# A change to a kernel

A Trainium2 kernel in Tile for eight cores. Each change is traced through the code before it is run; then its result is given, and at the end why.

## The inputs

From the reference program:

~~~python
kernel_name = 'mk_xattn_ffn_d1_seqx_r8_c1fb85'
~~~

The reference program's inputs, by name, type and shape, before any split over the cores:

~~~text
x: bfloat16 [32, 64, 128]
ctx_768: bfloat16 [32, 64, 96]
L0_xattn_Wq: bfloat16 [128, 128]
L0_xattn_Wk: bfloat16 [128, 96]
L0_xattn_Wv: bfloat16 [128, 96]
L0_xattn_Wo: bfloat16 [128, 128]
L0_ffn_Wr: bfloat16 [128, 8]
L0_ffn_W1: bfloat16 [8, 128, 512]
L0_ffn_b1: bfloat16 [8, 512]
L0_ffn_W2: bfloat16 [8, 512, 128]
L0_ffn_b2: bfloat16 [8, 128]
~~~

## The kernel

This version passes the check below.

~~~python
import numpy as np
import ml_dtypes
import concourse.bass as bass
from concourse import mybir
BF = mybir.dt.bfloat16
F16 = mybir.dt.float16
F32 = mybir.dt.float32
I32 = mybir.dt.int32
ALU = mybir.AluOpType
ACTF = mybir.ActivationFunctionType
AX = mybir.AxisListType
ET = mybir.EngineType
ROWS = ("core_a", "core_b", "hbm")
E, F, D, H, DK, CAP = 8, 512, 128, 16, 8, 64
SLOTS = E * CAP
STEP = 128
SCALE = float(DK) ** -0.5
SAFE = 1e25
def input_shard_spec():
    return {"x": (ROWS, None, None), "ctx_768": (ROWS, None, None)}
def _consts():
    upper = np.triu(np.ones((128, 128)), 1)
    base = np.tile(np.arange(8) * STEP, (128, 1))
    expand = np.zeros((128, SLOTS))
    for e in range(E):
        expand[e::32, e * CAP : (e + 1) * CAP] = 1
    root = (128 * 1e-5) ** 0.5
    eps = np.full((128, 1), float(ml_dtypes.bfloat16(root / 128)))
    eps[0] += root - eps.sum()
    return np.concatenate([upper, base, expand, eps], 1).astype(ml_dtypes.bfloat16)
def _scalars():
    p = np.arange(128)
    mask = np.stack([(p % 32 // 8 == j) for j in range(4)], 1)
    key = np.stack([STEP * (2 * ch + p // 64) + p % 64 for ch in range(4)], 1)
    e = np.arange(8)
    weight = np.tile(np.concatenate([STEP * e, STEP * (7 - e)]), (128, 1))
    misc = np.stack([p < 64, p >= 64, 64 + p % 64, STEP * p], 1)
    return np.concatenate([mask, key, weight, misc], 1).astype(np.float32)
def kernel(tc, ins, outs):
    nc = tc.nc
    x, ctx, out = ins["x"], ins["ctx_768"], outs[0]
    Wq, Wk, Wv, Wo = (ins["L0_xattn_W" + n] for n in "qkvo")
    Wr, W1, b1, W2, b2 = (ins["L0_ffn_" + n] for n in ("Wr", "W1", "b1", "W2", "b2"))
    V, A, T, G = nc.vector, nc.scalar, nc.tensor, nc.gpsimd
    cst_d = nc.inline_tensor(_consts(), name="cst")
    cf_d = nc.inline_tensor(_scalars(), name="cf")
    with (
        tc.sbuf_pool(name="sb", bufs=1) as sb,
        tc.psum_pool(name="ps", bufs=1) as ps,
        tc.manual_schedule(engines={ET.PE, ET.Activation, ET.DVE, ET.Pool}),
    ):
        def S(shape, dt=BF, name=None):
            return sb.tile(shape, dt, name=name, tag=name)
        banks = [ps.tile([128, 512], F32, name=f"bank{i}", tag=f"bank{i}") for i in range(8)]
        def P(bank, off, shape, name=None):
            n = int(np.prod(shape[1:]))
            v = banks[bank][0 : shape[0], off // 4 : off // 4 + n]
            dims = "abcd"[: len(shape) - 1]
            if len(shape) > 2:
                v = v.rearrange(f"p ({' '.join(dims)}) -> p {' '.join(dims)}", **dict(zip(dims, shape[1:])))
            return v
        def transpose(dst, src, rows=None):
            T.matmul(dst, lhsT=src, rhs=eye[:], start=True, stop=True)
        nc.scalar.preload_act_table_set("natural_log_exp_and_others")
        ct = S([128, 2, 96], BF, "ct")
        eye = S([128, 128], BF, "eye")
        G.memset(eye[:], 0.0)
        G.affine_select(out=eye[:], in_=eye[:], compare_op=ALU.not_equal, fill=1.0, base=0, pattern=[[-1, 128]],
                        channel_multiplier=1)
        xt = S([128, 2, 128], BF, "xt")
        nc.sync.dma_start(out=xt[:], in_=x[:, :, :].flatten_outer_dims().rearrange("(p t) d -> p t d", p=128))
        nc.sync.dma_start(out=ct[:], in_=ctx[:, :, :].flatten_outer_dims().rearrange("(p t) d -> p t d", p=128))
        wq, wk, wv, wo = S([128, 128], BF, "wq"), S([128, 96], BF, "wk"), S([128, 96], BF, "wv"), S([128, 128], BF, "wo")
        wr = S([128, 8], BF, "wr")
        for t, w in ((wk, Wk), (wq, Wq), (wv, Wv), (wo, Wo), (wr, Wr)):
            nc.sync.dma_start(out=t[:], in_=w[:, :])
        w1 = S([128, E, F], BF, "w1")
        nc.sync.dma_start(out=w1[:], in_=W1[:, :, :].rearrange("e d f -> d e f"))
        b1t = S([128, F], BF, "b1t")
        for c in range(4):
            nc.sync.dma_start(out=b1t[32 * c : 32 * c + 8, :], in_=b1[:, :])
        b2t = S([40, D], BF, "b2t")
        for c in range(2):
            nc.sync.dma_start(out=b2t[32 * c : 32 * c + 8, :], in_=b2[:, :])
        w2 = S([128, E, 4, D], BF, "w2")
        nc.sync.dma_start(out=w2[:], in_=W2[:, :, :].rearrange("e (p c) d -> p e c d", c=4))
        cf = S([128, 28], F32, "cf")
        G.dma_start(out=cf[:], in_=cf_d[:, :])
        cst = S([128, 128 + 8 + SLOTS + 1], BF, "cst")
        G.dma_start(out=cst[:], in_=cst_d[:, :])
        epsc = cst[:, 136 + SLOTS : 137 + SLOTS]
        upper, base, expand = cst[:, 0:128], cst[:, 128:136], cst[:, 136 : 136 + SLOTS]
        mask, slotid, weight, misc = cf[:, 0:4], cf[:, 4:8], cf[:, 8:24], cf[:, 24:28]
        iota = S([128, E, CAP], F16, "iota")
        G.iota(iota[:], pattern=[[STEP, E], [1, CAP]], base=0, channel_multiplier=0, allow_small_or_imprecise_dtypes=True)
        ones = S([128, 128], BF, "ones")
        V.memset(ones[:], 1.0)
        eps = S([128, 1], F32, "eps")
        V.memset(eps[:], 1e-5)
        vaug = S([128, 2, H, 2, 9], BF, "vaug")
        V.memset(vaug[:], 0.0)
        for b2_ in range(2):
            V.memset(vaug[64 * b2_ : 64 * b2_ + 64, :, :, b2_, 8:9], 1.0)
        ic = S([128, 2, 128], BF, "ic")
        V.tensor_scalar(out=ic[:, 1], in0=eye[:], scalar1=-1.0 / 128, scalar2=None, op0=ALU.add)
        V.tensor_copy(out=ic[:, 0], in_=eye[:])
        cen = ic[:, 1]
        every = S([128, 8, 2, 128], BF, "every")
        mine = S([128, 2, 128], BF, "mine")
        def warm(n, bank, cols=64, off=0):
            for _ in range(n):
                T.matmul(banks[bank][:, off : off + cols], lhsT=ones[:], rhs=ones[:, 0:cols], start=True, stop=True)
        def warm64(n, bank, cols=128, off=256):
            for _ in range(n):
                for k in range(2):
                    T.matmul(banks[bank][64 * k : 64 * k + 64, off : off + cols], lhsT=ones[:, 0:64], rhs=ones[:, 0:cols],
                             start=True, stop=True, tile_position=(0, 64 * k))
        xTp, cTp = P(0, 0, [128, 2, 128]), P(1, 0, [96, 2, 128])
        wkTp, wqTp, wvTp = P(2, 0, [96, 128]), P(3, 0, [128, 128]), P(7, 1024, [96, 128])
        xcp, kp, qp, rbc, vp = P(0, 0, [128, 2, 128]), P(4, 0, [128, 256]), P(5, 0, [128, 256]), P(6, 0, [128, 256]), P(7, 0, [128, 2, 128])
        sp = [P(g, 0, [128, 2, 4, 64]) for g in range(4)]
        xT = S([128, 2, 128], BF, "xT")
        xc = S([128, 4, 2, 32], BF, "xc")
        cT = S([96, 4, 2, 32], BF, "cT")
        wqT, wkT, wvT = S([128, 128], BF, "wqT"), S([96, 128], BF, "wkT"), S([96, 128], BF, "wvT")
        kT = S([128, 256], BF, "kT")
        km = S([128, 4, 256], BF, "km")
        rb = S([128, 256], BF, "rb")
        qT = S([128, 256], BF, "qT")
        st = S([128, 2, 6], F32, "st")
        mv = S([128, 2, 2], F32, "mv")
        rstd = S([128, 2], F32, "rstd")
        rstd16 = S([128, 2], BF, "rstd16")
        PT = S([128, 4, 2, 4, 64], BF, "PT")
        warm(33, 7)
        for t in range(2):
            V.bn_stats(out=st[:, t, :], in_=xt[:, t, :])
            transpose(xTp[:, t, :], xt[:, t, :])
        for t in range(2):
            V.bn_aggr(out=mv[:, t, :], in_=st[:, t, :])
        A.copy(out=xT[:], in_=xTp[:])
        warm(4, 7)
        for t in range(2):
            transpose(cTp[:, t, :], ct[:, t, :])
        A.activation(out=rstd[:], in_=mv[:, :, 1], func=ACTF.Ln, bias=eps[:])
        A.activation(out=rstd16[:], in_=rstd[:], func=ACTF.Exp, scale=-0.5)
        A.copy(out=cT[:], in_=cTp[:].rearrange("d t (b q) -> d b t q", b=4))
        warm(1, 7)
        transpose(wkTp[:], wk[:])
        T.matmul(xcp[:].rearrange("d t k -> d (t k)"), lhsT=cen, rhs=xT[:].rearrange("d t k -> d (t k)"), start=True, stop=True)
        V.tensor_copy(out=wkT[:], in_=wkTp[:])
        transpose(wqTp[:], wq[:])
        A.copy(out=xc[:], in_=xcp[:].rearrange("d t (b q) -> d b t q", b=4))
        V.tensor_copy(out=wqT[:], in_=wqTp[:])
        for t in range(2):
            T.matmul(rbc[:].rearrange("d (b t q) -> d t b q", b=4, t=2)[:, t], lhsT=rstd16[:, t : t + 1].to_broadcast([128, 128]),
                     rhs=eye[:].rearrange("k (b q) -> k b q", b=4), start=True, stop=True)
        V.tensor_copy(out=rb[:], in_=rbc[:])
        T.matmul(kp[:], lhsT=wkT[:], rhs=cT[:].rearrange("d b t q -> d (b t q)"), start=True, stop=True)
        warm(1, 7)
        T.matmul(qp[:], lhsT=wqT[:], rhs=xc[:].rearrange("d b t q -> d (b t q)"), start=True, stop=True)
        transpose(wvTp[:], wv[:])
        A.copy(out=kT[:], in_=kp[:])
        V.tensor_tensor(out=qT[:], in0=qp[:], in1=rb[:], op=ALU.mult)
        A.activation(out=km[:, 2, :], in_=kp[:], func=ACTF.Copy, scale=mask[:, 2:3])
        G.tensor_tensor(out=km[:, 3, :], in0=kT[:], in1=mask[:, 3:4].to_broadcast([128, 256]), op=ALU.mult)
        for j in range(2):
            V.tensor_scalar(out=km[:, j, :], in0=kT[:], scalar1=mask[:, j : j + 1], scalar2=None, op0=ALU.mult)
        A.copy(out=wvT[:], in_=wvTp[:])
        warm(11, 0)
        eye16 = S([128, 128], F16, "eye16")
        G.tensor_copy(out=eye16[:], in_=eye[:])
        for j in (2, 0, 3, 1):
            for bp in range(2):
                for b2_ in range(2):
                    cs = slice(128 * bp + 64 * b2_, 128 * bp + 64 * b2_ + 64)
                    for g in range(4):
                        r = slice(32 * g, 32 * g + 32)
                        T.matmul(sp[g][64 * b2_ : 64 * b2_ + 64, bp, j], lhsT=km[r, j, cs], rhs=qT[r, cs],
                                 start=True, stop=True, tile_position=(32 * g, 64 * b2_))
        for p in range(2):
            T.matmul(vp[:, p, :], lhsT=cT[:, 2 * p : 2 * p + 2].rearrange("d b t q -> d (b t q)"), rhs=wvT[:],
                     start=True, stop=True)
        for g in range(4):
            A.activation(out=PT[:, g], in_=sp[g], func=ACTF.Exp, scale=SCALE)
        for b2_ in range(2):
            r = slice(64 * b2_, 64 * b2_ + 64)
            V.tensor_copy(out=vaug[r, :, :, b2_, 0:8], in_=vp[r].rearrange("k b (h d) -> k b h d", h=H))
        warm64(4, 5)
        woP, rp, wop = P(6, 0, [128, 256]), P(6, 1024, [128, 8]), P(7, 0, [128, 8])
        T.matmul(woP[:], lhsT=wo[:], rhs=ic[:].rearrange("k a o -> k (a o)"), start=True, stop=True)
        T.matmul(rp, lhsT=cen, rhs=wr[:], start=True, stop=True)
        wrh = S([128, 2, 8], BF, "wrh")
        V.tensor_copy(out=wrh[:, 0, :], in_=rp)
        V.tensor_tensor(out=wrh[:, 1, :], in0=rp, in1=wrh[:, 0, :], op=ALU.subtract)
        wox = S([128, 256], BF, "wox")
        V.tensor_copy(out=wox[:], in_=woP[:])
        wowr = S([128, 8], BF, "wowr")
        po = [P(b, 0, [128, n, 2, 9]) for b, n in ((4, 8), (5, 4), (6, 4))]
        oTp = [P(2 + i, 0, [128, 128]) for i in range(2)]
        o = S([128, 2, H, 8], BF, "o")
        rden = S([128, H, 2], F32, "rden")
        cum, lg = P(7, 0, [128, 2, 8]), P(0, 0, [128, 2, 8])
        x1c = [P(1, 0, [128, 129]), P(4, 0, [128, 129])]
        def acc(out, lhsT, rhs, start, stop=False, pos=None):
            kw = {} if pos is None else {"tile_position": pos}
            T.matmul(out, lhsT=lhsT, rhs=rhs, start=start, stop=stop, skip_group_check=True, **kw)
        def o_transpose(hh):
            for b2_ in range(2):
                T.matmul(oTp[b2_][64 * hh : 64 * hh + 64], lhsT=o[:, b2_, 8 * hh : 8 * hh + 8].rearrange("q h d -> q (h d)"),
                         rhs=eye[:], start=True, stop=True, tile_position=(0, 64 * hh))
        def pv(g):
            p = po[max(0, g - 1)]
            for j in range(4):
                h = 4 * g + j
                for bp in range(2):
                    T.matmul(p[64 * bp : 64 * bp + 64, h % (8 if g < 2 else 4)].rearrange("q b d -> q (b d)"), lhsT=PT[:, g, bp, j, :],
                             rhs=vaug[:, bp, h].rearrange("k b d -> k (b d)"), start=True, stop=True,
                             tile_position=(0, 64 * bp))
        def normalise(h0, h1):
            hs, p = slice(h0, h1), po[max(0, h0 // 4 - 1)]
            V.reciprocal(out=rden[:, hs], in_=p[:, :, :, 8])
            V.tensor_tensor(out=o[:, :, hs].rearrange("q b h d -> q h b d"), in0=p[:, :, :, 0:8],
                            in1=rden[:, hs].unsqueeze(3).to_broadcast([128, h1 - h0, 2, 8]), op=ALU.mult)
        pv(0)
        pv(1)
        normalise(0, 8)
        warm64(7, 5)
        pv(2)
        normalise(8, 12)
        T.matmul(wop, lhsT=wo[:], rhs=wrh[:, 0, :], start=True, stop=False)
        T.matmul(wop, lhsT=wo[:], rhs=wrh[:, 1, :], start=False, stop=True)
        pv(3)
        normalise(12, 16)
        V.tensor_copy(out=wowr[:], in_=wop)
        o_transpose(0)
        warm64(10, 2)
        o_transpose(1)
        for t in range(2):
            acc(lg[:, t, :], xT[:, t, :], wrh[:, 0, :], t == 0)
            acc(lg[:, t, :], xT[:, t, :], wrh[:, 1, :], False)
        for t in range(2):
            acc(x1c[t][:, 0:128], xT[:, t, :], ic[:, 1], True)
            acc(x1c[t][:, 128:129], ones[:], epsc, False)
            acc(cum[:, t, :], eye[:], base, t == 0)
        bad = S([128, 32], BF, "bad")
        rok = S([128, 2, 32], F32, "rok")
        rd = rden[:].rearrange("p h b -> p (h b)")
        G.tensor_scalar(out=rok[:, 0], in0=rd, scalar1=1.0 / SAFE, scalar2=-512.0, op0=ALU.is_ge, op1=ALU.mult)
        G.tensor_scalar(out=rok[:, 1], in0=rd, scalar1=SAFE, scalar2=None, op0=ALU.is_le)
        G.tensor_tensor(out=rok[:, 0], in0=rok[:, 0], in1=rok[:, 1], op=ALU.mult)
        G.tensor_scalar(out=bad[:, 0:32], in0=rok[:, 0], scalar1=512.0, scalar2=None, op0=ALU.add)
        oT = S([128, 2, 2, 2, 32], BF, "oT")
        def o_evac():
            for b2_, cp in ((0, A.copy), (1, V.tensor_copy)):
                cp(out=oT[:, :, :, b2_, :].rearrange("i t b q -> i b t q"),
                   in_=oTp[b2_].rearrange("i (b t q) -> i b t q", b=2, t=2))
        o_evac()
        def oTt(t):
            return oT[:, t].rearrange("i b c q -> i (b c q)")
        for t in range(2):
            acc(lg[:, t, :], oTt(t), wowr[:], False, True)
        for t in range(2):
            acc(x1c[t][:, 0:128], oTt(t), wox[:, 128:256], False, True)
        yp = P(6, 0, [128, 2, 128])
        for t in range(2):
            acc(yp[:, t], xT[:, t, :], ic[:, 0], t == 0)
            acc(yp[:, t], oTt(t), wox[:, 0:128], False)
        warm(8, 5, 128, 256)
        mx = S([128, 2], F32, "mx")
        V.tensor_reduce(out=mx[:], in_=lg[:], axis=AX.X, op=ALU.max)
        oh = S([128, 2, 8], BF, "oh")
        V.tensor_tensor(out=oh[:], in0=lg[:], in1=mx[:].unsqueeze(2).to_broadcast([128, 2, 8]), op=ALU.is_equal)
        cnt = P(6, 1024, [128, 8])
        for t in range(2):
            acc(cnt, ones[:], oh[:, t, :], False, t == 1)
        acc(P(6, 1056, [128, 32]), ones[:], bad[:], False, True)
        acc(cum[:, 0, :], upper, oh[:, 0, :], False, True)
        acc(cum[:, 1, :], ones[:], oh[:, 0, :], False)
        acc(cum[:, 1, :], upper, oh[:, 1, :], False, True)
        dlt = S([128, 2, 8], F32, "dlt")
        V.tensor_tensor(out=dlt[:], in0=lg[:], in1=mx[:].unsqueeze(2).to_broadcast([128, 2, 8]), op=ALU.subtract)
        ssq = S([128, 2], F32, "ssq")
        sqs = S([128, 2, 129], BF, "sqs")
        xl = S([128, 2, 128], BF, "xl")
        key = S([128, 2], F32, "key")
        scr = S([128, 2, 8], F32, "scr")
        rstd2 = S([128, 2], F32, "rstd2")
        for t in range(2):
            A.activation(out=sqs[:, t], in_=x1c[t], func=ACTF.Square, scale=128.0 ** -0.5, accum_out=ssq[:, t : t + 1])
        A.activation(out=rstd2[:], in_=ssq[:], func=ACTF.Ln)
        A.activation(out=rstd2[:], in_=rstd2[:], func=ACTF.Exp, scale=-0.5)
        for t in range(2):
            V.tensor_copy(out=xl[:, t], in_=x1c[t][:, 0:128])
        nc.scalar.preload_act_table_set("gelu_and_others")
        ovw = S([128, 2, 8], F32, "ovw")
        ovi = S([128, 2], I32, "ovi")
        vb = S([128, 2], F32, "vb")
        same = S([128, 1], F32, "same")
        def rank(t):
            V.scalar_tensor_tensor(out=scr[:, t], in0=cum[:, t], scalar=1.0, in1=oh[:, t], op0=ALU.mult, op1=ALU.mult,
                                   accum_out=key[:, t : t + 1])
        V.scalar_tensor_tensor(out=ovw[:], in0=cnt.unsqueeze(1).to_broadcast([128, 2, 8]), scalar=float(CAP),
                               in1=weight.rearrange("p (k e) -> p k e", k=2), op0=ALU.is_gt, op1=ALU.mult)
        rank(0)
        rank(1)
        V.tensor_reduce(out=ovi[:], in_=ovw[:], axis=AX.X, op=ALU.max)
        w1o, w2o = S([128, 2, F], BF, "w1o"), S([128, 2, 4, D], BF, "w2o")
        _, eid = nc.values_load_multi_w_load_instructions(ovi[0:1, 0:2], engines=[ET.SP], min_val=0, max_val=7 * STEP,
                                                          skip_runtime_bounds_check_because="a maximum of weights 0..7*STEP")
        row = [eid[0], 7 * STEP - eid[1]]
        for k in range(2):
            nc.sync.dma_start(out=w1o[:, k, :], in_=W1[:, :, :].rearrange("e d f -> (e d) f")[bass.ds(row[k], 128), :])
        for k in range(2):
            nc.sync.dma_start(out=w2o[:, k].rearrange("p c d -> p (c d)"),
                              in_=W2[:, :, :].rearrange("e (p c) d -> (e p) (c d)", c=4)[bass.ds(row[k], 128), :])
        pm = S([128, 2, SLOTS], BF, "pm")
        cut = [slice(0, 320), slice(320, 512)]
        gp = [P(4, 0, [128, 320]), P(5, 0, [128, 192])]
        xs = S([128, SLOTS], BF, "xs")
        h = S([128, 4, SLOTS], BF, "h")
        b1v = b1t[:].rearrange("e (p c) -> e c p", c=4)
        w1v = w1[:].rearrange("d e (p c) -> d e c p", c=4)
        hp = [P(c, 0, [128, SLOTS]) for c in range(4)]
        for c in range(4):
            T.matmul(hp[c], lhsT=b1v[32 * c : 32 * c + 8, c, :], rhs=expand[32 * c : 32 * c + 8, :], start=True, stop=False,
                     tile_position=(32 * c, 0))
        warm(4, 5, 128, 256)
        keyp = P(7, 1024, [128, 2, 128])
        key16 = S([128, 2], F16, "key16")
        G.tensor_copy(out=key16[:], in_=key[:])
        G.tensor_tensor(out=dlt[:], in0=dlt[:], in1=rstd2[:].unsqueeze(2).to_broadcast([128, 2, 8]), op=ALU.mult)
        for t in range(2):
            acc(keyp[:, t], key16[:, t : t + 1].to_broadcast([128, 128]), eye16[:], False, True)
        ind = S([8, 2], BF, "ind")
        expo = S([8, 128], BF, "expo")
        dio = S([128, 2, CAP], F16, "dio")
        pmo = S([128, 2, 2, CAP], BF, "pmo")
        keyo = S([128, 1], F32, "keyo")
        keyt = S([128, 2], F32, "keyt")
        th = S([128, 2, 8], F32, "th")
        t1 = S([128, 2, 8], F32, "t1")
        sm = S([128, 2], F32, "sm")
        keyb = S([128, 2, 128], F16, "keyb")
        for t in range(2):
            V.tensor_scalar(out=pm[:, t, :], in0=iota[:].rearrange("p e s -> p (e s)"), scalar1=key[:, t : t + 1],
                            scalar2=rstd2[:, t : t + 1], op0=ALU.is_equal, op1=ALU.mult)
            for i in range(2):
                T.matmul(gp[i], lhsT=xl[:, t, :], rhs=pm[:, t, cut[i]], start=(t == 0), stop=(t == 1))
        vd = S([128, 2], F32, "vd")
        hpo = P(7, 0, [128, 4, 128])
        V.tensor_copy(out=keyb[:], in_=keyp)
        G.tensor_copy(out=vb[:, 0:1], in_=ovi[:, 0:1])
        G.tensor_scalar(out=vb[:, 1:2], in0=ovi[:, 1:2], scalar1=-1.0, scalar2=float(7 * STEP), op0=ALU.mult, op1=ALU.add)
        G.tensor_scalar(out=ind[:], in0=vb[0:8], scalar1=misc[0:8, 3:4], scalar2=None, op0=ALU.is_equal)
        A.activation(out=th[:], in_=dlt[:], func=ACTF.Tanh, scale=0.5)
        G.tensor_copy(out=expo[:].rearrange("p (k s) -> p k s", k=2), in_=ind[:].unsqueeze(2).to_broadcast([8, 2, CAP]))
        G.tensor_scalar(out=t1[:], in0=th[:], scalar1=-1.0, scalar2=1.0, op0=ALU.mult, op1=ALU.add)
        V.scalar_tensor_tensor(out=dio[:], in0=iota[:, 0:1, :].to_broadcast([128, 2, CAP]), scalar=float(CAP),
                               in1=vb[:].unsqueeze(2).to_broadcast([128, 2, CAP]), op0=ALU.add, op1=ALU.add)
        A.copy(out=xs[:, cut[0]], in_=gp[0])
        V.tensor_copy(out=xs[:, cut[1]], in_=gp[1])
        G.tensor_scalar(out=same[:], in0=vb[:, 0:1], scalar1=vb[:, 1:2], scalar2=4096.0, op0=ALU.is_equal, op1=ALU.mult)
        G.tensor_copy(out=vd[:, 0:1], in_=vb[:, 0:1])
        G.tensor_tensor(out=vd[:, 1:2], in0=same[:], in1=vb[:, 1:2], op=ALU.add)
        G.tensor_tensor(out=keyt[:], in0=misc[:, 0:2], in1=vd[:], op=ALU.mult)
        V.reciprocal(out=t1[:], in_=t1[:])
        for t in range(2):
            V.tensor_scalar(out=pmo[:, t], in0=dio[:], scalar1=key[:, t : t + 1], scalar2=rstd2[:, t : t + 1],
                            op0=ALU.is_equal, op1=ALU.mult)
            if t == 0:
                V.tensor_reduce(out=sm[:], in_=t1[:], axis=AX.X, op=ALU.add)
        def up(c, e0=0, e1=E):
            for e in range(e0, e1):
                T.matmul(hp[c][:, e * CAP : (e + 1) * CAP], lhsT=w1v[:, e, c, :], rhs=xs[:, e * CAP : (e + 1) * CAP],
                         start=False, stop=(e == E - 1))
            if e1 == E:
                A.activation(out=h[:, c, :], in_=hp[c], func=ACTF.Gelu)
        gpo = P(6, 1536, [128, 128])
        xso = S([128, 128], BF, "xso")
        up(0)
        for c in range(4):
            acc(hpo[:, c, :], b1v[0:8, c, :], expo[0:8], c == 0)
        up(1)
        up(2, 0, 4)
        for t in range(2):
            acc(gpo, xl[:, t, :], pmo[:, t].rearrange("p k s -> p (k s)"), False, t == 1)
        up(2, 4)
        up(3)
        c4, s4 = S([1, 40], F32, "c4"), S([1, 2], F32, "s4")
        flag = S([1, 1], I32, "flag")
        row = P(6, 1024, [1, 40])
        V.tensor_scalar(out=sm[:], in0=sm[:], scalar1=2.0, scalar2=-8.0, op0=ALU.mult, op1=ALU.add)
        pmx = S([128, 2], BF, "pmx")
        with nc.allow_low_precision("bf16 matmul operand"):
            V.reciprocal(out=pmx[:], in_=sm[:])
        V.tensor_copy(out=xso[:], in_=gpo)
        V.tensor_reduce(out=s4[:, 1:2], in_=cnt[0:1], axis=AX.X, op=ALU.add)
        V.tensor_scalar(out=c4[:], in0=row, scalar1=2.0 * CAP, scalar2=4.0, op0=ALU.is_gt, op1=ALU.mult)
        G.tensor_tensor(out=keyo[:], in0=keyt[:, 0:1], in1=keyt[:, 1:2], op=ALU.add)
        G.tensor_tensor(out=keyo[:], in0=keyo[:], in1=misc[:, 2:3], op=ALU.add)
        pb = P(0, 0, [128, 2, 128])
        pmT = S([128, 5, 2, 128], BF, "pmT")
        for t in range(2):
            T.matmul(pb[:, t], lhsT=pmx[:, t : t + 1].to_broadcast([128, 128]), rhs=eye[:], start=True, stop=True)
        for ch in range(5):
            V.scalar_tensor_tensor(out=pmT[:, ch], in0=keyb[:], scalar=keyo[:] if ch == 4 else slotid[:, ch : ch + 1], in1=pb,
                                   op0=ALU.is_equal, op1=ALU.mult)
            if ch == 0:
                V.tensor_scalar(out=s4[:, 1:2], in0=s4[:, 1:2], scalar1=256.0, scalar2=None, op0=ALU.is_gt)
                V.scalar_tensor_tensor(out=c4[:], in0=row, scalar=float(CAP), in1=c4[:], op0=ALU.is_gt, op1=ALU.add,
                                       accum_out=s4[:, 0:1])
            if ch == 1:
                V.scalar_tensor_tensor(out=flag[:], in0=s4[:, 0:1], scalar=3.0, in1=s4[:, 1:2], op0=ALU.is_ge, op1=ALU.max)
        op = [P(4 + i, 0, [128, 2, 128]) for i in range(2)]
        os_ = S([128, 5, 128], BF, "os_")
        for ch in (0, 2, 1, 3):
            i = 32 * (ch // 2)
            r = slice(i, i + 8)
            acc(op[ch // 2][:, ch % 2, :], expand[r, 128 * ch : 128 * ch + 128], b2t[r], ch % 2 == 0, pos=(i, 0))
        def down(c, i):
            for ch in (2 * i, 2 * i + 1):
                for k in range(2):
                    e = 2 * ch + k
                    acc(op[ch // 2][64 * k : 64 * k + 64, ch % 2, :], h[:, c, e * CAP : (e + 1) * CAP], w2[:, e, c, :],
                        False, c == 3, (0, 64 * k))
        def unsort(ch):
            for t in range(2):
                acc(yp[:, t], pmT[:, ch, t, :], os_[:, ch, :], False, ch == 4)
        opo = P(1, 0, [128, 128])
        ho = S([128, 4, 128], BF, "ho")
        for c in range(4):
            for k in range(2):
                acc(hpo[:, c, CAP * k : CAP * k + CAP], w1o[:, k, :].rearrange("d (p c) -> d c p", c=4)[:, c, :],
                    xso[:, CAP * k : CAP * k + CAP], False, True)
        A.activation(out=ho[:], in_=hpo, func=ACTF.Gelu)
        acc(opo, expo[0:8], b2t[0:8], True)
        for c in range(4):
            for i in range(2):
                down(c, i)
        A.copy(out=os_[:, 0:2], in_=op[0])
        for c in range(4):
            for k in range(2):
                acc(opo[64 * k : 64 * k + 64, :], ho[:, c, CAP * k : CAP * k + CAP], w2o[:, k, c, :], False, c == 3, (0, 64 * k))
        A.copy(out=os_[:, 2:4], in_=op[1])
        V.tensor_copy(out=os_[:, 4], in_=opo)
        for ch in range(5):
            unsort(ch)
        slow = nc.values_load(flag[0:1, 0:1], engines=[ET.PE, ET.Activation, ET.DVE], min_val=0, max_val=1,
                              skip_runtime_bounds_check_because="a comparison")
        A.copy(out=mine[:], in_=yp)
        with tc.If(slow, preferred_fallthrough_block=False):
            Pq = S([128, 4, 2, 4, 64], BF, "Pq")
            sS = S([128, 2, 4, 64], F32, "sS")
            smx = S([128, 2, 4], F32, "smx")
            for g in range(4):
                r = slice(32 * g, 32 * g + 32)
                for j in range(4):
                    for bp in range(2):
                        for b2_ in range(2):
                            cs = slice(128 * bp + 64 * b2_, 128 * bp + 64 * b2_ + 64)
                            T.matmul(sp[g][64 * b2_ : 64 * b2_ + 64, bp, j], lhsT=qT[r, cs], rhs=km[r, j, cs],
                                     start=True, stop=True, tile_position=(32 * g, 64 * b2_))
                V.tensor_reduce(out=smx[:], in_=sp[g], axis=AX.X, op=ALU.max)
                V.tensor_tensor(out=sS[:], in0=sp[g], in1=smx[:].unsqueeze(3).to_broadcast([128, 2, 4, 64]), op=ALU.subtract)
                A.activation(out=Pq[:, g], in_=sS[:], func=ACTF.Exp, scale=SCALE)
                for j in range(4):
                    for bp in range(2):
                        for b2_ in range(2):
                            r = slice(64 * b2_, 64 * b2_ + 64)
                            T.matmul(sp[g][r, bp, j], lhsT=Pq[r, g, bp, j], rhs=eye[r, r], start=True, stop=True,
                                     tile_position=(64 * b2_, 64 * b2_))
                V.tensor_copy(out=PT[:, g], in_=sp[g])
            for g in range(4):
                pv(g)
            normalise(0, 8)
            normalise(8, 12)
            normalise(12, 16)
            for hh in range(2):
                o_transpose(hh)
            o_evac()
            for t in range(2):
                acc(lg[:, t, :], xT[:, t, :], wrh[:, 0, :], t == 0)
                acc(lg[:, t, :], xT[:, t, :], wrh[:, 1, :], False)
                acc(lg[:, t, :], oTt(t), wowr[:], False, True)
                acc(x1c[t][:, 0:128], xT[:, t, :], ic[:, 1], True)
                acc(x1c[t][:, 0:128], oTt(t), wox[:, 128:256], False, True)
            V.tensor_reduce(out=mx[:], in_=lg[:], axis=AX.X, op=ALU.max)
            first = S([128, 2, 8], F32, "first")
            fmx = S([128, 2], F32, "fmx")
            mx8 = mx[:].unsqueeze(2).to_broadcast([128, 2, 8])
            V.tensor_tensor(out=first[:], in0=lg[:], in1=mx8, op=ALU.is_equal)
            V.tensor_tensor(out=dlt[:], in0=lg[:], in1=mx8, op=ALU.subtract)
            V.scalar_tensor_tensor(out=first[:], in0=weight[:, 8:16].unsqueeze(1).to_broadcast([128, 2, 8]), scalar=1.0,
                                   in1=first[:], op0=ALU.add, op1=ALU.mult)
            V.tensor_reduce(out=fmx[:], in_=first[:], axis=AX.X, op=ALU.max)
            V.tensor_tensor(out=first[:], in0=first[:], in1=fmx[:].unsqueeze(2).to_broadcast([128, 2, 8]), op=ALU.is_equal)
            for t in range(2):
                A.activation(out=sqs[:, t, 0:128], in_=x1c[t][:, 0:128], func=ACTF.Square, accum_out=ssq[:, t : t + 1])
            A.activation(out=rstd2[:], in_=ssq[:], func=ACTF.Ln, scale=1.0 / 128, bias=eps[:])
            A.activation(out=rstd2[:], in_=rstd2[:], func=ACTF.Exp, scale=-0.5)
            for t in range(2):
                V.tensor_scalar(out=xl[:, t], in0=x1c[t][:, 0:128], scalar1=rstd2[:, t : t + 1], scalar2=None, op0=ALU.mult)
                A.activation(out=th[:, t], in_=dlt[:, t], func=ACTF.Exp, scale=rstd2[:, t : t + 1],
                             accum_out=sm[:, t : t + 1])
            V.reciprocal(out=sm[:], in_=sm[:])
            V.tensor_tensor(out=first[:], in0=first[:], in1=sm[:].unsqueeze(2).to_broadcast([128, 2, 8]), op=ALU.mult)
            xnp, x1p = P(5, 0, [128, 2, 128]), P(7, 0, [128, 2, 128])
            xnT = S([128, 2, 128], BF, "xnT")
            res = S([128, 2, 128], F32, "res")
            hs_ = S([128, 4, 256], BF, "hs_")
            for t in range(2):
                transpose(xnp[:, t, :], xl[:, t, :])
                acc(x1p[:, t, :], xT[:, t, :], ic[:, 0], t == 0)
                acc(x1p[:, t, :], oTt(t), wox[:, 0:128], False, True)
            V.tensor_copy(out=xnT[:], in_=xnp)
            V.tensor_copy(out=res[:], in_=x1p)
            for e in range(E):
                sel = expand[0:8, e * CAP : e * CAP + 1]
                for c in range(4):
                    T.matmul(hp[c][:, 0:256], lhsT=b1v[0:8, c, :], rhs=sel.to_broadcast([8, 256]), start=True, stop=False)
                    T.matmul(hp[c][:, 0:256], lhsT=w1v[:, e, c, :], rhs=xnT[:].rearrange("d t k -> d (t k)"), start=False,
                             stop=True)
                    A.activation(out=hs_[:, c], in_=hp[c][:, 0:256], func=ACTF.Gelu)
                for t in range(2):
                    T.matmul(op[t][:, 0], lhsT=sel.to_broadcast([8, 128]), rhs=b2t[0:8], start=True, stop=False)
                    for c in range(4):
                        T.matmul(op[t][:, 0], lhsT=hs_[:, c, 128 * t : 128 * t + 128], rhs=w2[:, e, c, :], start=False,
                                 stop=(c == 3))
                    V.scalar_tensor_tensor(out=res[:, t], in0=op[t][:, 0], scalar=first[:, t, e : e + 1], in1=res[:, t],
                                           op0=ALU.mult, op1=ALU.add)
            A.copy(out=mine[:], in_=res[:])
        ovw_ = out[:, :, :].flatten_outer_dims().rearrange("(r p t) d -> p r t d", r=8, p=128)
        pieces = [slice(0, 24), slice(24, 64), slice(64, 104), slice(104, 128)]
        with tc.collective(replica_groups=[list(range(8))], shared_outs=[every[:]], sems=4) as cc:
            for i, r in enumerate(pieces):
                cc.remote_dma_broadcast_einops(every[r], mine[r], remote_sem=cc.sems[i], repeat="R p t f -> S p R t f")
            for i, r in enumerate(pieces):
                cc.wait_inc(cc.sems[i], 16, acquire=[every[r]])
                nc.sync.dma_start(out=ovw_[r], in_=every[r])
~~~

## The check

Each version is built for the chip and then run in the instruction-level simulator with its race detector on. The run must end, and the outputs must be finite and agree with the reference within bounds. A version can fail by a data race, a semaphore race, a deadlock, NaN or inf, wrong values, a read of memory that it has not written, or a refusal by the build. The simulator fills memory that was never written with NaN and refuses most reads of bytes that still belong to an earlier tile. Tile gives a tile its slot at its first write; tiles of one tag take their slots in the order in which the code first writes them, while other ready work may be reordered; a deadlock over slots is found when the kernel is built.

## Change 1, to the kernel above

~~~diff
--- before.py
+++ after.py
@@ -328,8 +328,8 @@
         warm(4, 5, 128, 256)
         keyp = P(7, 1024, [128, 2, 128])
         key16 = S([128, 2], F16, "key16")
+        G.tensor_tensor(out=dlt[:], in0=dlt[:], in1=rstd2[:].unsqueeze(2).to_broadcast([128, 2, 8]), op=ALU.mult)
         G.tensor_copy(out=key16[:], in_=key[:])
-        G.tensor_tensor(out=dlt[:], in0=dlt[:], in1=rstd2[:].unsqueeze(2).to_broadcast([128, 2, 8]), op=ALU.mult)
         for t in range(2):
             acc(keyp[:, t], key16[:, t : t + 1].to_broadcast([128, 128]), eye16[:], False, True)
         ind = S([8, 2], BF, "ind")
@@ -352,12 +352,14 @@
         V.tensor_copy(out=keyb[:], in_=keyp)
         G.tensor_copy(out=vb[:, 0:1], in_=ovi[:, 0:1])
         G.tensor_scalar(out=vb[:, 1:2], in0=ovi[:, 1:2], scalar1=-1.0, scalar2=float(7 * STEP), op0=ALU.mult, op1=ALU.add)
+        A.activation(out=th[:], in_=dlt[:], func=ACTF.Tanh, scale=0.5)
         G.tensor_scalar(out=ind[:], in0=vb[0:8], scalar1=misc[0:8, 3:4], scalar2=None, op0=ALU.is_equal)
-        A.activation(out=th[:], in_=dlt[:], func=ACTF.Tanh, scale=0.5)
         G.tensor_copy(out=expo[:].rearrange("p (k s) -> p k s", k=2), in_=ind[:].unsqueeze(2).to_broadcast([8, 2, CAP]))
         G.tensor_scalar(out=t1[:], in0=th[:], scalar1=-1.0, scalar2=1.0, op0=ALU.mult, op1=ALU.add)
         V.scalar_tensor_tensor(out=dio[:], in0=iota[:, 0:1, :].to_broadcast([128, 2, CAP]), scalar=float(CAP),
                                in1=vb[:].unsqueeze(2).to_broadcast([128, 2, CAP]), op0=ALU.add, op1=ALU.add)
+        for c in range(4):
+            acc(hpo[:, c, :], b1v[0:8, c, :], expo[0:8], c == 0)
         A.copy(out=xs[:, cut[0]], in_=gp[0])
         V.tensor_copy(out=xs[:, cut[1]], in_=gp[1])
         G.tensor_scalar(out=same[:], in0=vb[:, 0:1], scalar1=vb[:, 1:2], scalar2=4096.0, op0=ALU.is_equal, op1=ALU.mult)
@@ -370,22 +372,18 @@
                             op0=ALU.is_equal, op1=ALU.mult)
             if t == 0:
                 V.tensor_reduce(out=sm[:], in_=t1[:], axis=AX.X, op=ALU.add)
-        def up(c, e0=0, e1=E):
-            for e in range(e0, e1):
+        def up(c):
+            for e in range(E):
                 T.matmul(hp[c][:, e * CAP : (e + 1) * CAP], lhsT=w1v[:, e, c, :], rhs=xs[:, e * CAP : (e + 1) * CAP],
                          start=False, stop=(e == E - 1))
-            if e1 == E:
-                A.activation(out=h[:, c, :], in_=hp[c], func=ACTF.Gelu)
+            A.activation(out=h[:, c, :], in_=hp[c], func=ACTF.Gelu)
         gpo = P(6, 1536, [128, 128])
         xso = S([128, 128], BF, "xso")
         up(0)
-        for c in range(4):
-            acc(hpo[:, c, :], b1v[0:8, c, :], expo[0:8], c == 0)
         up(1)
-        up(2, 0, 4)
+        up(2)
         for t in range(2):
             acc(gpo, xl[:, t, :], pmo[:, t].rearrange("p k s -> p (k s)"), False, t == 1)
-        up(2, 4)
         up(3)
         c4, s4 = S([1, 40], F32, "c4"), S([1, 2], F32, "s4")
         flag = S([1, 1], I32, "flag")
~~~

### Trace

1. The hunks, in order.
   - Hunk 1 swaps two Pool instructions: the `dlt` scaling now precedes the `key16` copy. SBUF only.
   - Hunk 2a moves the `Tanh` into `th` one line up, past the Pool write of `ind`.
   - Hunk 2b places the four `hpo` bias matmuls (bank 7, reading `b1v[0:8]` and `expo`) after `dio` and before the `xs` copies.
   - Hunk 3 drops `e0, e1` from `up`, removes the old `hpo` loop after `up(0)`, and joins `up(2, 0, 4)` and `up(2, 4)`, so the `gpo` matmuls (bank 6) follow all of `up(2)`.

2. Hunk 1: does either Pool line need the other? The scaling reads `dlt` (written by the Vector subtract) and `rstd2` (written by the ScalarE `Exp`). Both writes stand well above. The copy reads `key`, written by `rank(0)` and `rank(1)`, also above. Neither output is an input of the other. `keyp` reads `key16` on the line after both, so that write still precedes its reader. Only start times can move, that of `keyp` among them.

3. Hunk 2a: is `dlt` scaled before `Tanh` reads it? Its writer is `G.tensor_tensor(out=dlt[:]...`, before the `for t` loop of `keyp`, so yes. On ScalarE the neighbours are unchanged: nothing of ScalarE stood between the old place and the new one. The reader `G.tensor_scalar(out=t1[:], in0=th[:]...` still follows.

4. Hunk 2b, operands: is `expo` written when the first bias matmul reads it? The new order is `vb[:, 0:1]`, `vb[:, 1:2]`, `Tanh`, `ind`, `expo`, `t1`, `dio`, then `hpo`. The write is `G.tensor_copy(out=expo[:].rearrange(...` on all 8 partitions and 128 columns, and the reader takes `expo[0:8]`. It closes there. The weights `b1v[0:8, c, :]` are [8, 128] from the DMA for c = 0, already the pattern of the old loop.

5. Hunk 2b, bank 7: `hpo = P(7, 0, [128, 4, 128])` covers fp32 columns 0..511, and `keyp = P(7, 1024, ...)` covers 256..511 of the same bank. Could the bias overwrite keys not yet read? The only reader of `keyp` is `V.tensor_copy(out=keyb[:], in_=keyp)`, printed before `vb`, hence before the moved loop. The matmul therefore takes a write-after-read dependency on it, with a same-bank dependency besides, so no PE write overlaps the Vector read. `cum` at columns 0..15 was last read by `rank(1)`, earlier still. Later code reads `keyb`, not `keyp`.

6. Bits of bank 7: c = 0 starts with `c == 0` true, which by the Trainium skill's PSUM page clears the bits of the whole bank on the quadrants written, here all four. It writes columns 0..127. c = 1 and c = 3 write 128..255 and 384..511 with bits clear, so they overwrite. After c = 3 every bit is set, and the later `w1o` products with `False` add. No matmul between touches bank 7: `up` uses banks 0..3, `gpo` bank 6.

7. Do row tiles meet in one bank? The bias has K = 8 on rows 0..7 and its neighbours are K = 128 matmuls into `gp` (banks 4, 5) and `up(0)` (bank 0). The previous writer of bank 7, `keyp`, has K = 128, but `keyp` is read into `keyb` between, which needs `keyp` complete. No shared bank in flight.

8. Can the moved loop block for ever? PE now waits, before `up(0)`, for Pool's `expo` and Vector's `keyb`. `expo` needs `ind`, `vb`, `ovi`; `ovi` comes from Vector before `pm`. `keyb` needs `keyp` and the Vector queue through `pm`, all before. Pool's `t1` waits for `Tanh`, which needs only `dlt`. Nothing in that chain waits on `up(0)`, so no cycle forms; the loop merely may delay `up(0)`.

9. Hunk 3: `up(c)` runs e = 0..7, columns 0..63, a middle 192..255, last 448..511, with `stop` at e = 7, then one `Gelu` per c. All remaining calls pass one argument. For c = 2 the same eight matmuls run, without `gpo` in their midst.

10. `gpo` at columns 384..511 of bank 6: bits were cleared by `acc(yp[:, t], ..., t == 0)` and no later start touches bank 6 before it; `cnt` and `bad` end at column 295. t = 0 overwrites, t = 1 adds. `pmo` is written above, and `xso` is copied after `up(3)` and read by `ho`'s products later.

11. Every moved access keeps its writer above and its readers below. The riskiest is the earlier `hpo` start over `keyp`, closed by `V.tensor_copy(out=keyb[:], in_=keyp)` standing before it. No allocation grows. The forecast is a pass.

Verdict before the run: it passes the check (chance of passing: 96 in 100).

### Result

The version passed the check.

## Why change 1 passed

A near version read memory that it had not written, or went out of bounds:

~~~text
concourse.bass_interp.WorkerFailure: Worker process crashed during simulation: 1 (exit code 1), 2 (exit code 1), 3 (exit code 1), 4 (exit code 1), 5 (exit code 1), 6 (exit code 1), 7 (exit code 1), 8 (exit code 1)
Worker 1 raised RuntimeError: Attempt to read data for sbuf tensor expo_524 (id: 71) accessed memory that's uninitialized
(The other workers' errors are in this exception's `raised`, and on stderr.)
~~~

From that version to this one:

~~~diff
--- before.py
+++ after.py
@@ -353,6 +353,4 @@
         G.tensor_copy(out=vb[:, 0:1], in_=ovi[:, 0:1])
         G.tensor_scalar(out=vb[:, 1:2], in0=ovi[:, 1:2], scalar1=-1.0, scalar2=float(7 * STEP), op0=ALU.mult, op1=ALU.add)
-        for c in range(4):
-            acc(hpo[:, c, :], b1v[0:8, c, :], expo[0:8], c == 0)
         A.activation(out=th[:], in_=dlt[:], func=ACTF.Tanh, scale=0.5)
         G.tensor_scalar(out=ind[:], in0=vb[0:8], scalar1=misc[0:8, 3:4], scalar2=None, op0=ALU.is_equal)
@@ -361,4 +359,6 @@
         V.scalar_tensor_tensor(out=dio[:], in0=iota[:, 0:1, :].to_broadcast([128, 2, CAP]), scalar=float(CAP),
                                in1=vb[:].unsqueeze(2).to_broadcast([128, 2, CAP]), op0=ALU.add, op1=ALU.add)
+        for c in range(4):
+            acc(hpo[:, c, :], b1v[0:8, c, :], expo[0:8], c == 0)
         A.copy(out=xs[:, cut[0]], in_=gp[0])
         V.tensor_copy(out=xs[:, cut[1]], in_=gp[1])
~~~

The moved bias loop could most easily have broken at its moving operand, `expo[0:8]`. It is filled only by `G.tensor_copy(out=expo[:].rearrange("p (k s) -> p k s", k=2), ...)`, which needs `ind`, which needs `vb`. In this version the loop stands after that copy, behind the `dio` line, so the matmuls depend on a write the code has already issued.

The near version differs only in the loop's place: it stands after the `vb[:, 1:2]` line, before `ind` and `expo` are written. Dependencies follow the order in which the code accesses a tile, so a read placed before the first write has no writer to wait for. The message names exactly that tile: "sbuf tensor expo_524 ... accessed memory that's uninitialized". The rule comes from the code's order and the message.

The second risk is bank 7, where `hpo` covers columns 0 to 511 and `keyp` 256 to 511. `V.tensor_copy(out=keyb[:], in_=keyp)` stands before the loop in both versions, so the keys are out before the overwrite.

The trace in hindsight. The forecast was right. Step 4 decided it: it lists `ind`, `expo`, `t1`, `dio`, then `hpo`, and names the copy that fills all 8 partitions and 128 columns. Step 5 closes the overlap in bank 7, and step 6 the accumulate bits: c = 0 clears the bank, c = 1 to 3 overwrite, later products add. Step 10's "end at column 295" recounts: offset 1056 is column 264, plus 32 columns, last 295. Step 3 is right: the Pool `ind` line does not touch `dlt` or `th`.

The pass settles step 8's question of a cycle for the build and simulator; the chip is not run.

To carry over. When a matmul loop is moved earlier in a Tile kernel, check that the write of each operand still stands above it in the code, and that any bytes its PSUM output overlaps have had their last reader above it too.
